# A change to a kernel

A Trainium2 kernel in raw Bass. Each change is traced through the code before it is run; then its result is given, and at the end why.

## The inputs

From the reference program:

~~~python
kernel_name = 'mk_cond_seq_d2_seqx_r2_d04e05'
~~~

The reference program's inputs, by name, type and shape:

~~~text
x: float32 [2, 2048, 512]
itok_B_34_63: int32 [2]
fside_Bx16xSxS_0: float32 [2, 16, 2048, 2048]
condB_theta: float32 [2]
condB_phi: float32 [2]
mask_Bx1xSxS_bk0: bool [2, 1, 2048, 2048]
L0_cond_W_ada: float32 [512, 1024]
L0_cond_b_ada: float32 [1024]
L0_cond_Wq: float32 [512, 512]
L0_cond_bq: float32 [512]
L0_cond_Wk: float32 [512, 512]
L0_cond_bk: float32 [512]
L0_cond_Wv: float32 [512, 512]
L0_cond_bv: float32 [512]
L0_cond_Wo: float32 [512, 512]
L0_cond_bo: float32 [512]
L0_cond_W1: float32 [512, 2048]
L0_cond_b1: float32 [2048]
L0_cond_W2: float32 [2048, 512]
L0_cond_b2: float32 [512]
L0_cond_g2: float32 [512]
L0_cond_beta2: float32 [512]
~~~

## The kernel

This version passes the check below. Parts that the changes do not touch are left out, as marked.

~~~python
import math
from contextlib import ExitStack
import numpy as np
import concourse.bass as bass
from concourse import mybir
F32 = mybir.dt.float32
F32R = mybir.dt.float32r
BF16 = mybir.dt.bfloat16
U8 = mybir.dt.uint8
I32 = mybir.dt.int32
ALU = mybir.AluOpType
ACT = mybir.ActivationFunctionType
AXIS_X = mybir.AxisListType.X
P = 128
B, S, D, F = 2, 2048, 512, 2048
H = 16
DH = D // H
DB = D // P
FB = F // P
TOK = 512
QT = TOK // P
NS = S // TOK
NU = B * NS
KB = S // P
EPS = 1e-5
MASKED = -3.0e38
R = 2 * QT
TRIPS = B * S // (R * P) * H
QSCALE = 1.0 / math.sqrt(DH)
NUM_STEPS, RESCALE = 100.0, 4000.0
# ... lines 31 to 33 left out
ROUNDER = 1.5 * 2.0**23
SIN_MAX = 3.1415925
def chain(eng, sem, base):
    count = [0]
    def link(ins):
        count[0] += 1
        ins.then_inc(sem, 1)
        eng.wait_ge(sem, base + count[0])
    link.count = count
    return link
class Streams:
    EARLY = 2
    def __init__(self, nc, sem, ctx):
        with ExitStack() as rounded:
            self.keys = rounded.enter_context(nc.sbuf_tensor("keys", [P, 2, S], F32R))
            self.queries = rounded.enter_context(nc.sbuf_tensor("queries", [P, 2, TOK], F32R))
        self.keys_again = ctx.enter_context(nc.sbuf_tensor("keys_again", [P, 2, S], F32))
        self.queries_again = ctx.enter_context(nc.sbuf_tensor("queries_again", [P, 2, TOK], F32))
        self.ring = ctx.enter_context(nc.sbuf_tensor("ring", [P, R, S], F32))
        self.penb = ctx.enter_context(nc.sbuf_tensor("penb", [P, R, S], BF16))
# ... lines 54 to 56 left out
        self.q_in = [sem(f"q_in{i}") for i in range(2)]
        self.masked = sem("masked")
class Stored:
    def __init__(self, groups, values, xm, pen, per_tile):
        self.groups, self.values, self.xm, self.pen, self.per_tile = groups, values, xm, pen, per_tile
    def all_groups(self, eng):
        for s in self.groups:
            eng.wait_ge(s, 16 + NU * self.per_tile)
        eng.wait_ge(self.values, 16 + NU * 16)
    def first_values(self, eng):
        eng.wait_ge(self.values, 16 + NS * 16)
def of_head(rows, b, h):
    group, member = b * DB + h // 4, h % 4
    return rows[bass.ds(group, 1)].rearrange("o (r m) n -> (o m) r n", m=4)[bass.ds(member, 1)].rearrange("o r n -> (o r) n")
PE_MASKED = 192
POOL_MASKED = S - PE_MASKED
def phase_a(nc, sem, streams, side, x, timestep, mask, theta, phi, W_ada, b_ada, Wq, bq, Wk, bk, Wv, bv, freqs,
            q_rows, k_rows, v_heads, xm_scratch, pen_scratch, ident, trig):
    with ExitStack() as ctx:
        def sb(name, shape, dt=F32):
            return ctx.enter_context(nc.sbuf_tensor(name, shape, dt))
# ... lines 78 to 112 left out
        bankT = [ctx.enter_context(nc.psum_tensor(f"a_T{i}", [P, TOK], F32)) for i in range(4)]
        bankG = [ctx.enter_context(nc.psum_tensor(f"a_G{i}", [P, TOK], F32)) for i in range(4)]
# ... lines 115 to 147 left out
        NG = 3 * DB
        STORES = 2 * 64
        PREFETCHED = Streams.EARLY + 2
        TURN_AFTER = 8
        LN_LINKS, PART_LINKS = 4, 2 * DB
        def by_dim(columns):
            return columns.rearrange("p (h d) -> p d h", d=DH)
        def first_tile(u):
            return isinstance(u, int) and u == 0
        def last_tile(u):
            return isinstance(u, int) and u == NU - 1
        block = ctx.enter_context(nc.Block())
        @block.gpsimd
        def _(pool):
            nc.gpsimd.memset(ident[:], 0.0).then_inc(const_ready, 1)
            pool.wait_ge(const_ready, 1)
            nc.gpsimd.affine_select(out=ident[:], in_=ident[:], compare_op=ALU.not_equal, fill=1.0,
                                    base=0, pattern=[[-1, P]], channel_multiplier=1).then_inc(const_ready, 1)
            pool.wait_ge(streams.bias_in[0], 16)
            pool.wait_ge(streams.pen_in[0], 16)
            ring, penb = streams.ring, streams.penb
            nc.gpsimd.tensor_tensor(ring[:, 0, 0:POOL_MASKED], ring[:, 0, 0:POOL_MASKED], penb[:, 0, 0:POOL_MASKED], ALU.add).then_inc(streams.masked, 1)
        @block.sync
        def _(sp):
            def row(v, n):
                return v.rearrange("(o n) -> o n", o=1).to_broadcast([P, n])
# ... lines 174 to 188 left out
            def store_xm(v):
                sp.wait_ge(xm_ready, v + 1)
                sp.dma_start(xm_scratch[bass.ds(v, 1)].rearrange("u p n -> (u p) n"),
                             xm.rearrange("p t n -> p (t n)")).then_inc(xm_stored, 16)
            def attention_tile(j):
                sp.dma_start(streams.ring[:, j, :], side[0, j * P:(j + 1) * P, :]).then_inc(streams.bias_in[j], 16)
                sp.dma_start(streams.penb[:, j, :], pen_scratch[0, :, j * S:(j + 1) * S]).then_inc(streams.pen_in[j], 16)
            def attention_head():
                sp.wait_ge(stored[0], 16 + NS * STORES)
                sp.wait_ge(pen_stored, 16 + 16)
                sp.dma_start(streams.keys[:, 0, :].bitcast(F32), of_head(k_rows, 0, 0)).then_inc(streams.k_in, 16)
                sp.dma_start(streams.queries[:, 0, :].bitcast(F32), of_head(q_rows, 0, 0)[:, 0:TOK]).then_inc(streams.q_in[0], 16)
            def store_pen(u):
                sp.wait_ge(pen_ready, u * QT + QT)
                sp.dma_start(pen_scratch[bass.ds(u, 1)].rearrange("u p n -> (u p) n"),
                             pen.rearrange("p t n -> p (t n)")).then_inc(pen_stored, 16)
            def tile(u):
                b, s = u // NS, u % NS
                for g in range(2 * DB):
# ... lines 208 to 215 left out
                    i = g % 4
                    to = k_rows if g < DB else q_rows
                    parts = (part_hi, part_lo, part_lo, part_hi) if g < DB else (part_hi, part_lo, part_hi, part_lo)
                    for n, part in enumerate(parts):
                        sp.dma_start(to[bass.ds(b * DB + i, 1), n * P:(n + 1) * P, bass.ds(s * TOK, TOK)].rearrange("o r n -> (o r) n"),
                                     part[:, i, :].bitcast(F32)).then_inc(stored[i], 16)
                if not last_tile(u):
# ... lines 223 to 233 left out
        def _(act):
            def load_x(u):
                act.dma_start(xin, x[bass.ds(u, 1)].rearrange("u (t p) n -> p (u t) n", p=P)).then_inc(x_in, 16)
            def load_mask(u):
                act.dma_start(mask_in, mask[bass.ds(u, 1)].rearrange("u (t p) n -> p (u t) n", p=P)).then_inc(mask_ld, 16)
            def permute(w, loaded):
                nc.scalar.copy(w[:].rearrange("p c (i d h) -> p (c i) d h", d=DH, h=4),
                               loaded.rearrange("p c (i h d) -> p (c i) d h", d=DH, h=4)).then_inc(by_dim_ready, 1)
            def spread(v):
                act.wait_ge(var_ready, v + 1)
                nc.scalar.activation(std[:], mean_var[:, :, 1], ACT.Sqrt, bias=eps_a[:]).then_inc(std_ready, 1)
            def store_values(u):
                b, s = u // NS, u % NS
                act.wait_ge(proj_used, u * NG + NG + 4)
                act.dma_start(v_heads[bass.ds(b * H, H), :, bass.ds(s * QT * DH, QT * DH)].rearrange("h p n -> p h n"),
                              v_out.rearrange("p h t d -> p h (t d)")).then_inc(v_stored, 16)
            def copy_turned(v):
                for c in range(DB):
                    act.wait_ge(xt_psum, v * DB + c + 1 + 4)
                    if not first_tile(v):
                        if c < DB - 1:
                            act.wait_ge(xt_free, (v - 1) * (DB - 1) + c + 1)
                        else:
                            act.wait_ge(proj_ready, v * NG)
                    nc.scalar.copy(xT[:, c, :], bankT[c][:]).then_inc(xt_ready, 1)
            def penalty(u, t):
                if t == 0:
                    act.wait_ge(mask_ld, u * 16 + 16)
                    act.wait_ge(pen_stored, u * 16 + 16)
                nc.scalar.activation(pen[:, t, :], mask_in[:, t, :], ACT.Copy, scale=MASKED).then_inc(pen_ready, 1)
# ... lines 264 to 300 left out
        def _(dve):
# ... lines 302 to 327 left out
            def ln_link(ins, v, n):
                ins.then_inc(ln_chain, 1)
                dve.wait_ge(ln_chain, v * LN_LINKS + n)
# ... lines 331 to 361 left out
            def of_batch(rows, v):
                if isinstance(v, int):
                    return rows[:, v // NS, :]
                return rows[:, bass.ds(v // NS, 1), :].rearrange("p o n -> p (o n)")
            def modulation(b):
                dve.wait_ge(ada_ready, 2 * b + (1 if b == 0 else 2))
                nc.vector.scalar_tensor_tensor(out=scale1[:, b, :], in0=bankG[2 * b][:], scalar=1.0,
                                               in1=b_ada_all[:, 0:D], op0=ALU.add, op1=ALU.add).then_inc(ada_used, 1)
                dve.wait_ge(ada_ready, 2 * b + (2 if b == 0 else 3))
                nc.vector.tensor_tensor(shift[:, b, :], bankG[2 * b + 1][:], b_ada_all[:, D:2 * D], ALU.add).then_inc(ada_used, 1)
# ... lines 372 to 409 left out
            def modulation(b):
                for half_ in range(2):
                    for c in range(DB):
                        last = nc.tensor.matmul(bankG[2 * b + half_][:], emb_wide[:, 2 * c + b, :],
                                                w_ada[:, c, half_ * D:(half_ + 1) * D], start=(c == 0), stop=(c == DB - 1))
                    last.then_inc(ada_ready, 1)
            def turn(v):
                pe.wait_ge(xm_ready, v + 1)
                for c in range(DB):
                    for t in range(QT):
                        last = nc.tensor.transpose(bankT[c][:, t * P:(t + 1) * P], xm[:, t, c * P:(c + 1) * P], ident[:])
                    last.then_inc(xt_psum, 1)
# ... lines 422 to 457 left out
class Programs:
    def __init__(self, sync, gpsimd, scalar, vector, tensor, left=None):
        self.sync, self.gpsimd, self.scalar, self.vector, self.tensor = sync, gpsimd, scalar, vector, tensor
        self.left = left
class Left:
    def __init__(self, ring, penb, probT, keys, queries, values, scores, bankT, bank_ctx,
                 masked, scored, added, exp_done, turned, pv_done, ctx_copied, ctx_stored, SCORED0, TURNED0, PV0):
        self.ring, self.penb, self.probT = ring, penb, probT
        self.keys, self.queries, self.values = keys, queries, values
        self.scores, self.bankT, self.bank_ctx = scores, bankT, bank_ctx
        self.masked, self.scored, self.added, self.exp_done, self.turned = masked, scored, added, exp_done, turned
        self.pv_done, self.ctx_copied, self.ctx_stored = pv_done, ctx_copied, ctx_stored
        self.SCORED0, self.TURNED0, self.PV0 = SCORED0, TURNED0, PV0
def phase_b(nc, sem, ctx, streams, stored, PREFETCHED, side, q_rows, k_rows, v_heads, pen_scratch, ctx_scratch, ident, sums_all, low_all):
    CH = 2
    CW = S // CH
    N = 512
    QR = KB // 4
    GROUPS = B * S // (R * P)
    NT = TRIPS * R
    UNITS = TRIPS * 2
    assert QR * P == N
    def sb(name, shape, dt=F32):
        return ctx.enter_context(nc.sbuf_tensor(name, shape, dt))
    ring, penb = streams.ring, streams.penb
    keys, queries = streams.keys, streams.queries
    values = sb("values", [P, 2, KB, DH])
    low_part = sb("low_part", [P, R])
    low = sb("low", [P, R])
# ... lines 487 to 489 left out
    scores = [ctx.enter_context(nc.psum_tensor(f"scores{i}", [P, CW], F32)) for i in range(CH)]
    bankT = [ctx.enter_context(nc.psum_tensor(f"b_T{i}", [P, N], F32)) for i in range(3)]
    bank_ctx = ctx.enter_context(nc.psum_tensor("bank_ctx", [P, TOK], F32))
    bias_in, pen_in, k_in, q_in, masked = streams.bias_in, streams.pen_in, streams.k_in, streams.q_in, streams.masked
    v_in = [sem(f"v_in{i}") for i in range(2)]
    identb_ready = sem("identb_ready")
    scored = sem("scored")
    added = sem("added")
    low_kept = sem("low_kept")
    exp_done = sem("exp_done")
    turned = sem("turned")
    out_act = sem("out_act")
    out_dve = sem("out_dve")
    pv_done = sem("pv_done")
    ctx_copied = sem("ctx_copied")
    ctx_stored = sem("ctx_stored")
    SCORED0, TURNED0, PV0 = 2 * R * CH, 4 * R, 2
    def turn_bank(t, n):
        return bankT[(0, 1, 2, 0)[n] if t % 2 == 0 else (2, 1, 0, 2)[n]]
    def sync(sp):
        def load_head(b, pair, h, first):
            it = (b * (GROUPS // B) + pair) * H + h
            for j in range(R):
                i, hh, qt = it * R + j, j // QT, j % QT
                if known(it) and j < PREFETCHED:
                    continue
                if known(it):
                    after_first_stage(sp, j)
                else:
                    sp.wait_ge(turned, i * 4 + 4)
                sp.dma_start(ring[:, j, :], side[bass.ds(b * H + h, 1), bass.ds((pair * R + j) * P, P), :].rearrange("o q k -> (o q) k")).then_inc(bias_in[j], 16)
                if first:
                    sp.dma_start(penb[:, j, :], pen_scratch[bass.ds(b * NS + pair * 2 + hh, 1), :, qt * S:(qt + 1) * S].rearrange("o p n -> (o p) n")).then_inc(pen_in[j], 16)
                if j == 0:
                    sp.wait_ge(scored, it * R * CH + R * CH)
                    sp.dma_start(keys[:, bass.ds(it % 2, 1), :].rearrange("p o n -> p (o n)").bitcast(F32),
                                 of_head(k_rows, b, h)).then_inc(k_in, 16)
                if qt == 0:
                    sp.wait_ge(scored, it * R * CH + (R + QT * (1 + hh)) * CH)
                    sp.dma_start(queries[:, hh, :].bitcast(F32),
                                 of_head(q_rows, b, h)[:, bass.ds((pair * 2 + hh) * TOK, TOK)]).then_inc(q_in[hh], 16)
        def after_first_stage(sp, j):
            if j == PREFETCHED:
                sp.wait_ge(stored.pen, 16 + NU * 16)
                sp.wait_ge(stored.xm, NU * 16)
            if j == R - 1:
                stored.all_groups(sp)
        def load_group(b, pair):
            load_head(b, pair, 0, True)
            with sp.Fori(1, H) as h:
                load_head(b, pair, h, False)
        load_group(0, 0)
        with sp.Fori(1, GROUPS) as g:
            load_group(g // (GROUPS // B), g % (GROUPS // B))
    def gpsimd(pool):
        def mask(g, h, j):
            pool.wait_ge(bias_in[j], (g * H + h) * 16 + 16)
            pool.wait_ge(pen_in[j], g * 16 + 16)
            nc.gpsimd.tensor_tensor(ring[:, j, 0:POOL_MASKED], ring[:, j, 0:POOL_MASKED], penb[:, j, 0:POOL_MASKED], ALU.add).then_inc(masked, 1)
        for j in range(1, R):
            mask(0, 0, j)
        with pool.Fori(1, H) as h:
            for j in range(R):
                mask(0, h, j)
        with pool.Fori(1, GROUPS) as g:
            with pool.Fori(0, H) as h:
                for j in range(R):
                    mask(g, h, j)
    def known(v):
        return isinstance(v, int)
    def live(number, count):
        return not known(number) or 0 <= number < count
    def need(eng, s, v):
        if not known(v) or v > 0:
            eng.wait_ge(s, v)
    def trips(eng, step, after):
        for j in range(R):
            step(0, j)
        with eng.Fori(1, TRIPS) as it:
            for j in range(R):
                step(it, j)
        after(-1)
        for j in range(R):
            step(TRIPS, j)
            after(j)
    def closing(it, j):
        return it * 2 - 2 if j < QT else it * 2 - 1
    def column(all_tiles, it, j):
        if known(it):
            return all_tiles[:, it, j:j + 1]
        return all_tiles[:, bass.ds(it, 1), j:j + 1].rearrange("p o n -> p (o n)")
    def vector(dve, after):
        nc.vector.tensor_copy(identb[:], ident[:]).then_inc(identb_ready, 1)
        def copy_quarter(it, j, n, lag):
            t, k = it * R + j - lag, (j - lag) % R
            hh, q = k // QT, k % QT
            if known(t) and t == 0 and n == 2:
                stored.all_groups(dve)
            if live(t, NT):
                dve.wait_ge(turned, TURNED0 + t * 4 + n + 1)
                if q == 0 and n == 2:
                    dve.wait_ge(pv_done, PV0 - 1 + (it * 2 if j == 2 else it * 2 + 1))
                nc.vector.tensor_copy(probT[:, hh, QR * n:QR * (n + 1), q * P:(q + 1) * P],
                                      turn_bank(k, n)[:].rearrange("p (c q) -> p c q", c=QR)).then_inc(out_dve, 1)
        def add(it, j, c):
            i = it * R + j
            if live(i, NT):
                dve.wait_ge(scored, SCORED0 + i * CH + c + 1)
                if c == 0:
                    dve.wait_ge(masked, i + 1)
                else:
                    dve.wait_ge(added, i * CH + c)
                    if j == 0:
                        need(dve, low_kept, it)
# ... lines 604 to 609 left out
        def step(it, j):
            add(it, j, 0)
            copy_quarter(it, j, 3, 3)
            add(it, j, 1)
            copy_quarter(it, j, 2, 2)
        trips(dve, step, after)
    def scalar(act, after):
        def load_values(it, hh):
            batch, h = it // (TRIPS // B), it % H
            act.dma_start(values[:, hh, :, :].rearrange("p k d -> p (k d)"),
                          v_heads[bass.ds(batch * H + h, 1)].rearrange("o p n -> (o p) n")).then_inc(v_in[hh], 16)
        act.sem_inc(ctx_stored, 16)
        stored.first_values(act)
        load_values(0, 0)
        load_values(0, 1)
        def step(it, j):
            i = it * R + j
            if live(i - 1, NT):
                k, trip = (j - 1) % R, it if j else it - 1
                act.wait_ge(added, i * CH)
                if j == 0:
                    nc.scalar.copy(low_all[:, bass.ds(trip, 1), :].rearrange("p o n -> p (o n)"), low[:]).then_inc(low_kept, 1)
                nc.scalar.activation(ring[:, k, :], ring[:, k, :], ACT.Exp, bias=low[:, k:k + 1], scale=-1.0,
                                     accum_out=column(sums_all, trip, k)).then_inc(exp_done, 1)
            if live(i - 2, NT):
# ... lines 635 to 638 left out
                for n in (0, 1):
                    act.wait_ge(turned, TURNED0 + (i - 2) * 4 + n + 1)
                    if q == 0 and n == 0:
                        act.wait_ge(pv_done, PV0 - 1 + (it * 2 if j == 2 else it * 2 + 1))
# ... lines 643 to 645 left out
            if j % QT == 1 and live(unit, UNITS):
                act.wait_ge(pv_done, PV0 + unit + 1)
                act.wait_ge(ctx_stored, unit * 16 + 16)
                nc.scalar.copy(ctxp[:], bank_ctx[:]).then_inc(ctx_copied, 1)
                if not known(it) or it < TRIPS:
                    load_values(it, hh)
            if j % QT == 2 and live(unit, UNITS):
                trip = it - 1
                act.wait_ge(ctx_copied, unit + 1)
                act.dma_start(ctx_scratch[bass.ds((trip // H) * 2 * H + hh * H + trip % H, 1)].rearrange("o p n -> (o p) n"),
                              ctxp[:]).then_inc(ctx_stored, 16)
        trips(act, step, after)
    def tensor(pe, after):
        pe.sem_inc(scored, SCORED0)
        pe.sem_inc(turned, TURNED0)
        pe.sem_inc(pv_done, PV0)
        pe.wait_ge(identb_ready, 1)
        def score(it, j, c):
            i, hh, q = it * R + j, j // QT, j % QT
            if live(i, NT):
                if j == 0 and c == 0:
                    pe.wait_ge(k_in, it * 16 + 16)
                if q == 0 and c == 0:
                    pe.wait_ge(q_in[hh], it * 16 + 16)
                need(pe, added, i * CH + c - 1)
            for n in range(CW // N):
                if n == CW // N - 1:
                    free_before_turn(it, j, c)
                if live(i, NT):
                    last = nc.tensor.matmul(scores[c][:, n * N:(n + 1) * N], queries[:, hh, q * P:(q + 1) * P],
                                            keys[:, bass.ds(it % 2, 1), c * CW + n * N:c * CW + (n + 1) * N].rearrange("p o n -> p (o n)"),
                                            start=True, stop=not (c == CH - 1 and n == CW // N - 1))
            if live(i, NT):
                if c == CH - 1:
                    pe.wait_ge(pen_in[j], (it // H) * 16 + 16)
                    last = nc.tensor.matmul(scores[c][:, CW - PE_MASKED:CW], identb[:], penb[:, j, POOL_MASKED:S],
                                            start=False, stop=True)
                last.then_inc(scored, 1)
        def free_before_turn(it, j, c):
            t = it * R + j - 2
            if live(t, NT):
                if c == 0:
                    pe.wait_ge(exp_done, t + 1)
                else:
                    need(pe, out_dve, t * 2 - 1)
        def turn(it, j, n):
# ... lines 692 to 705 left out
            if live(t, NT):
                last.then_inc(turned, 1)
        def weighed(it, j):
            unit = it * 2 - 2 if j < 2 else it * 2 - 1 if j < 6 else it * 2
            return (j - 2) % QT, unit, 1 if 2 <= j < 6 else 0
        def copied_before_weigh(it, j):
            n, unit, hh = weighed(it, j)
            if live(unit, UNITS):
                pe.wait_ge(out_act if n < 2 else out_dve, (unit * QT + QT - 1) * 2 + n % 2 + 1)
        def weigh(it, j):
            n, unit, hh = weighed(it, j)
            if live(unit, UNITS) and n == 0:
                pe.wait_ge(v_in[hh], it * 16 if j == 2 else it * 16 + 16)
                need(pe, ctx_copied, unit)
            for c in range(4):
                if live(unit, UNITS):
                    last = nc.tensor.matmul(bank_ctx[DH * c:DH * (c + 1), :], values[:, hh, QR * n + c, :],
                                            probT[:, hh, QR * n + c, :], start=(n == 0), stop=(n == 3))
            if live(unit, UNITS) and n == 3:
                last.then_inc(pv_done, 1)
        def step(it, j):
            score(it, j, 0)
            score(it, j, 1)
            turn(it, j, 0)
            turn(it, j, 1)
            weigh(it, j)
            turn(it, j, 2)
            turn(it, j, 3)
        trips(pe, step, after)
    return Programs(sync, gpsimd, scalar, vector, tensor,
                    Left(ring, penb, probT, streams.keys_again, streams.queries_again, values, scores, bankT, bank_ctx,
                         masked, scored, added, exp_done, turned, pv_done, ctx_copied, ctx_stored, SCORED0, TURNED0, PV0))
def phase_c(nc, sem, ctx, left, ctx_scratch, xm_scratch, Wo, bo, W1, b1, W2, b2, g2, beta2, out, ident, trig, sums_all, low_all,
            recip_scratch):
    CH = 2
    LAST = (TRIPS - 1) * R
    LAST_BY_TILE = 4
    def sb(name, shape, dt=F32):
        return ctx.enter_context(nc.sbuf_tensor(name, shape, dt))
    def f32(place):
        return place if place.dtype == F32 else place.bitcast(F32)
    def places(block, first, count):
        return f32(block[:, first:first + count, :]).rearrange("p r n -> p (r n)")
    ring, penb = left.ring, left.penb
    w1 = ring[:, 0:4, :]
    w2 = places(ring, 4, 4).rearrange("p (f n) -> p f n", n=D)
    wo = f32(left.keys[:, 0, :]).rearrange("p (c n) -> p c n", n=D)
    parts = places(penb, 0, 4).rearrange("p (a k n) -> p a k n", a=2, n=TOK)
    xm_in = places(penb, 4, 2).rearrange("p (t n) -> p t n", n=D)
    per_row = places(penb, 6, 1).rearrange("p (a n) -> p a n", n=TOK)
    g2_all, beta2_all = places(penb, 7, 1)[:, 0:D], places(penb, 7, 1)[:, D:2 * D]
    bo_all, b2_all = (left.queries[:, i, :] for i in range(2))
    first_parts = [parts[:, 0], parts[:, 1]] + [ring[:, i, :].rearrange("p (k n) -> p k n", n=TOK) for i in range(2)]
    first_wide = per_row.rearrange("p a (t n) -> p a t n", t=QT)
    early, late_half = (left.probT[:, i].rearrange("p k n -> p (k n)") for i in range(2))
    ctxT = early[:, 0:DB * TOK].rearrange("p (c n) -> p c n", n=TOK)
    x2 = early[:, DB * TOK:3 * DB * TOK].rearrange("p (a t n) -> p a t n", a=2, n=D)
    hn = early[:, 3 * DB * TOK:4 * DB * TOK].rearrange("p (t n) -> p t n", n=D)
    hT = late_half[:, 0:2 * DB * TOK].rearrange("p (a c n) -> p a c n", a=2, n=TOK)
    hidden = late_half[:, 2 * DB * TOK:3 * DB * TOK].rearrange("p (f n) -> p f n", n=TOK)
    y = late_half[:, 3 * DB * TOK:4 * DB * TOK].rearrange("p (t n) -> p t n", n=D)
    spare = f32(left.keys[:, 1, :])
    gate = spare[:, 0:2 * TOK].rearrange("p (a n) -> p a n", n=TOK)
    rot_a = spare[:, 2 * TOK:4 * TOK].rearrange("p (a n) -> p a n", n=D)
    rot_b = left.values[:].rearrange("p a k d -> p (a k d)").rearrange("p (a n) -> p a n", n=D)
    b1_col = sb("b1_col", [P, FB])
    b1_scaled = sb("b1_scaled", [P, FB])
    eps_c = sb("eps_c", [P, 1])
    cosines = sb("cosines", [P, B, 2])
    sines = sb("sines", [P, B, 2])
    stats = sb("stats_c", [P, QT, 6])
    mean_var = sb("mean_var_c", [P, QT, 2])
    std = sb("std_c", [P, QT])
    rstd = sb("rstd_c", [P, QT])
    acc = [bank[:] for bank in left.bankT] + [left.bank_ctx[:]]
    fore = [left.scores[0][:, i * TOK:(i + 1) * TOK] for i in range(2)]
    up = [left.scores[1][:, i * TOK:(i + 1) * TOK] for i in range(2)]
    first_fore = fore + up
    vec_in = sem("vec_in")
    wo_in, w1_in, w2_in = sem("wo_in"), sem("w1_in"), sem("w2_in")
    consts_ready = sem("consts_ready")
    bo_in = sem("bo_in")
    first_ld = [sem(f"first_ld{i}") for i in range(DB)]
    wide_ready = sem("wide_ready")
    wide_turned = sem("wide_turned")
    part_ld, xm_ld = [sem(f"part_ld{i}") for i in range(2)], sem("xm_ld")
    halved = sem("halved")
    summed = sem("summed")
    recip_chain = sem("recip_chain")
    recip_ready = sem("recip_ready")
    recip_turned = sem("recip_turned")
    recip_copied = sem("recip_copied")
    recip_stored = [sem(f"recip_stored{i}") for i in range(2)]
    ctxT_ready = sem("ctxT_ready")
    wo_done = sem("wo_done")
    x2_ready = sem("x2_ready")
    first_chain, first_var, first_std, first_hn = sem("first_chain"), sem("first_var"), sem("first_std"), sem("first_hn")
    c_chain = sem("c_chain")
    residual_ready = sem("residual_ready")
    c_var, c_std = sem("c_var"), sem("c_std")
    hn_ready = sem("hn_ready")
    h_turned = sem("h_turned")
    hT_ready = sem("hT_ready")
    up_done = sem("up_done")
    gate_ready = sem("gate_ready")
    hid_ready = sem("hid_ready")
    down_done = sem("down_done")
    acc_read = sem("acc_read")
    rotated = sem("rotated")
    y_ready = sem("y_ready")
    y_stored = [sem(f"y_stored{i}") for i in range(2)]
    def need(eng, s, v):
        if not isinstance(v, int) or v > 0:
            eng.wait_ge(s, v)
    def of(buffer, u):
        return buffer[:, bass.ds(u % 2, 1)].rearrange("p o t n -> p (o t) n")
    GROUPS = TRIPS // H
    GC = H * R
    def of_groups(all_tiles, first, count):
        return all_tiles[:, first * H:(first + count) * H, :].rearrange("p t r -> p (t r)")
    def supertiles(eng, ffn, front, late):
        for f in range(FB + 2):
            ffn(0, f)
            front(1, f)
        for f in range(FB + 2):
            ffn(1, f)
            front(2, f)
            late(0, f)
        with eng.Fori(2, NU - 1) as u:
            for f in range(FB + 2):
                ffn(u, f)
                front(u + 1, f)
                late(u - 1, f)
        for f in range(FB + 2):
            ffn(NU - 1, f)
            late(NU - 2, f)
        for t in range(QT):
            late(NU - 1, t)
    def nothing(u, f):
        return
    def sync(sp):
        def row(v):
            return v.rearrange("(o n) -> o n", o=1).to_broadcast([P, D])
        def after_scores(j):
            sp.wait_ge(left.scored, left.SCORED0 + (LAST + j + 1) * CH)
            sp.wait_ge(left.masked, LAST + j + 1)
        def after_turns(j):
            sp.wait_ge(left.turned, left.TURNED0 + (LAST + j + 1) * 4)
        def load_parts(to, v, c, signal):
            for k in range(4):
                sp.dma_start(to[DH * k:DH * (k + 1)],
                             ctx_scratch[bass.ds(v * H + 4 * c + k, 1)].rearrange("o (g d) q -> d (o g) q", d=DH)).then_inc(signal, 16)
        def load_per_row(to, group, half, c, signal):
            sp.dma_start(to, recip_scratch[bass.ds(group * H + 4 * c, 4), bass.ds(half * TOK, TOK)]
                         .rearrange("h (o n) -> h o n", o=1).to_broadcast([4, DH, TOK])).then_inc(signal, 16)
        def load_xm(v):
            sp.dma_start(xm_in, xm_scratch[bass.ds(v, 1)].rearrange("o p (t n) -> p (o t) n", n=D)).then_inc(xm_ld, 16)
        def load_w1(c):
            sp.dma_start(w1[:, c, :], W1[c * P:(c + 1) * P, :]).then_inc(w1_in, 16)
        def load_w2(c):
            sp.dma_start(w2[:, 4 * c:4 * c + 4, :], W2.rearrange("(c p) n -> p c n", p=P)[:, 4 * c:4 * c + 4, :]).then_inc(w2_in, 16)
        sp.dma_start(b1_col[:], b1.rearrange("(c p) -> p c", p=P), allow_slow_non_contiguous=True).then_inc(vec_in, 16)
        sp.wait_ge(left.scored, left.SCORED0 + LAST * CH)
        sp.dma_start(wo, Wo.rearrange("(c p) n -> p c n", p=P)).then_inc(wo_in, 16)
        sp.wait_ge(left.ctx_stored, 16 + 2 * H * 16)
        after_scores(1)
        load_parts(first_parts[0], 0, 0, first_ld[0])
        after_turns(0)
        load_parts(first_parts[2], 0, 2, first_ld[2])
        after_scores(3)
        load_parts(first_parts[1], 0, 1, first_ld[1])
        sp.dma_start(bo_all, row(bo)).then_inc(bo_in, 16)
        after_turns(1)
        load_parts(first_parts[3], 0, 3, first_ld[3])
        after_scores(5)
        load_xm(0)
        for c in (2, 3):
            after_turns(c)
            load_w1(c)
        after_scores(7)
        sp.dma_start(b2_all, row(b2)).then_inc(vec_in, 16)
        sp.dma_start(g2_all, row(g2)).then_inc(vec_in, 16)
        sp.dma_start(beta2_all, row(beta2)).then_inc(vec_in, 16)
        for c in range(4):
            after_turns(4 + c)
            load_w2(c)
        for c in range(2):
            sp.wait_ge(ctxT_ready, 3 + c)
            load_w1(c)
        def load(v):
            sp.wait_ge(left.ctx_stored, 16 + (v // 2 + 1) * (2 * H * 16))
            for c in range(DB):
                sp.wait_ge(ctxT_ready, v * DB + c - 1)
                load_parts(parts[:, c % 2], v, c, part_ld[c % 2])
                load_per_row(per_row[:, c % 2], v // 2, v % 2, c, part_ld[c % 2])
            sp.wait_ge(x2_ready, v * QT)
            load_xm(v)
        sp.wait_ge(recip_stored[0], 16)
        load(1)
        sp.wait_ge(recip_stored[1], 16)
        with sp.Fori(2, NU) as v:
            load(v)
    def gpsimd(pool):
        def add_parts(place, v, c):
            nc.gpsimd.tensor_tensor(place[:, 0:2, :], place[:, 0:2, :], place[:, 2:4, :], ALU.add).then_inc(halved, 1)
            pool.wait_ge(halved, v * DB + c + 1)
            nc.gpsimd.tensor_tensor(place[:, 0, :], place[:, 0, :], place[:, 1, :], ALU.add).then_inc(summed, 1)
        def context(v, c):
            pool.wait_ge(part_ld[c % 2], (v - 1) * 160 + (c // 2) * 80 + 80)
            add_parts(parts[:, c % 2], v, c)
            pool.wait_ge(summed, v * DB + c + 1)
            if c == 0:
                pool.wait_ge(wo_done, v * QT)
            nc.gpsimd.tensor_tensor(ctxT[:, c, :], parts[:, c % 2, 0, :], per_row[:, c % 2], ALU.mult).then_inc(ctxT_ready, 1)
        def finish(u, t):
            pool.wait_ge(rotated, u * QT + t + 1)
            nc.gpsimd.tensor_tensor(rot_a[:, t % 2, :], rot_a[:, t % 2, :], rot_b[:, t % 2, :], ALU.add).then_inc(y_ready, 1)
            pool.wait_ge(y_ready, u * QT + t + 1)
            pool.dma_start(out[bass.ds(u, 1), t * P:(t + 1) * P, :].rearrange("o p n -> (o p) n"),
                           rot_a[:, t % 2, :]).then_inc(y_stored[t % 2], 16)
        for c in range(DB):
            pool.wait_ge(first_ld[c], 64)
            add_parts(first_parts[c], 0, c)
        pool.wait_ge(first_hn, QT)
        for c in range(DB):
            context(1, c)
        def between(v):
            context(v, 0)
            context(v, 1)
            finish(v - 2, 0)
            finish(v - 2, 1)
            context(v, 2)
            finish(v - 2, 2)
            context(v, 3)
            finish(v - 2, 3)
        with pool.Fori(2, NU) as v:
            between(v)
        for u in (NU - 2, NU - 1):
            for t in range(QT):
                finish(u, t)
        for i in range(2):
            pool.wait_ge(y_stored[i], NU * QT // 2 * 16)
    def keep_rows(act, recip_rows, first, count, n):
        act.wait_ge(recip_turned, n)
        nc.scalar.copy(of_groups(low_all, first, count), recip_rows[:, first * GC:(first + count) * GC]).then_inc(recip_copied, 1)
        act.wait_ge(recip_copied, n)
        act.dma_start(recip_scratch[first * H:(first + count) * H, :].rearrange("(g h) (j q) -> (h j) g q", h=H, q=P),
                      of_groups(low_all, first, count).rearrange("p (g q) -> p g q", q=P)).then_inc(recip_stored[n - 1], 16)
    def widen(act, c):
        act.wait_ge(recip_ready, 1)
        need(act, wide_turned, c - 1)
        nc.scalar.copy(first_wide[:, c % 2].rearrange("p t (h d) -> p t h d", d=DH),
                       sums_all[:, 4 * c:4 * c + 4, 0:QT].rearrange("p h (t o) -> p t h o", o=1).to_broadcast([P, QT, 4, DH])).then_inc(wide_ready, 1)
    def scalar_between(act, j):
        if j == 0:
            widen(act, 0)
            widen(act, 1)
        if j == 3:
            keep_rows(act, up[0], 0, 1, 1)
            widen(act, 2)
            widen(act, 3)
    def scalar(act):
        for t in range(QT):
            act.wait_ge(first_var, t + 1)
            nc.scalar.activation(std[:, t:t + 1], mean_var[:, t, 1:2], ACT.Sqrt, bias=eps_c[:]).then_inc(first_std, 1)
        for c in range(DB):
            act.wait_ge(h_turned, c + 1)
            nc.scalar.copy(hT[:, 0, c, :], acc[c]).then_inc(hT_ready, 1)
        def front(v, f):
            if isinstance(v, int) and v == 1 and f == 4:
                keep_rows(act, fore[0], 1, GROUPS - 1, 2)
            if f == 10:
                act.wait_ge(c_var, v)
                nc.scalar.activation(std[:], mean_var[:, :, 1], ACT.Sqrt, bias=eps_c[:]).then_inc(c_std, 1)
            if FB - DB <= f < FB:
                c = f - (FB - DB)
                act.wait_ge(h_turned, v * DB + c + 1)
                nc.scalar.copy(hT[:, bass.ds(v % 2, 1), c, :].rearrange("p o n -> p (o n)"), fore[c % 2]).then_inc(hT_ready, 1)
        def ffn(u, f):
            if isinstance(u, int) and u == 0 and f == 0:
                act.wait_ge(consts_ready, 1)
            if f < FB:
                act.wait_ge(up_done, u * FB + f + 1)
                act.wait_ge(hid_ready, u * FB + f + 3)
                nc.scalar.activation(gate[:, f % 2, :], up[f % 2], ACT.Sigmoid, scale=1.702,
                                     bias=b1_scaled[:, f:f + 1]).then_inc(gate_ready, 1)
        supertiles(act, ffn, front, nothing)
    def divisors(dve, undefined, first, count, n):
        cols = slice(first * GC, (first + count) * GC)
        sums = of_groups(sums_all, first, count)
        nc.vector.tensor_scalar(undefined[:, cols], of_groups(low_all, first, count), 2.0, 0.0, ALU.mult, ALU.mult)
        nc.vector.reciprocal(sums, sums).then_inc(recip_chain, 1)
        dve.wait_ge(recip_chain, n)
        nc.vector.tensor_tensor(sums, sums, undefined[:, cols], ALU.add).then_inc(recip_ready, 1)
    def vector_between(dve, j):
        if j == -1:
            dve.wait_ge(left.added, TRIPS * R * CH)
            divisors(dve, fore[1], 0, 1, 1)
    def vector(dve):
        LINKS = 6
        def first_front():
            def link(ins):
                count[0] += 1
                ins.then_inc(first_chain, 1)
                dve.wait_ge(first_chain, count[0])
            count = [0]
            def context(c):
                dve.wait_ge(summed, c + 1)
                dve.wait_ge(wide_turned, c + 1)
                nc.vector.tensor_tensor(ctxT[:, c, :], first_fore[c], first_parts[c][:, 0, :], ALU.mult).then_inc(ctxT_ready, 1)
            nc.vector.memset(eps_c[:], EPS)
            for b in range(B):
                for k in range(2):
                    nc.vector.tensor_copy(sines[:, b, k:k + 1], trig[:, 8 + 2 * k + b:9 + 2 * k + b])
                    nc.vector.tensor_copy(cosines[:, b, k:k + 1], trig[:, 12 + 2 * k + b:13 + 2 * k + b])
            dve.wait_ge(left.pv_done, left.PV0 + 2 * TRIPS - 1)
            for c in range(DB):
                context(c)
            dve.wait_ge(bo_in, 16)
            dve.wait_ge(xm_ld, 16)
            for t in range(QT):
                last = nc.vector.tensor_tensor(xm_in[:, t, :], xm_in[:, t, :], bo_all, ALU.add)
            link(last)
            dve.wait_ge(vec_in, 64)
            nc.vector.tensor_scalar(b1_scaled[:], b1_col[:], 1.702, None, ALU.mult).then_inc(consts_ready, 1)
            for t in range(QT):
                dve.wait_ge(wo_done, t + 1)
                nc.vector.tensor_tensor(x2[:, 0, t, :], first_fore[t], xm_in[:, t, :], ALU.add).then_inc(x2_ready, 1)
                dve.wait_ge(x2_ready, t + 1)
                dve.nop(nofuse=True)
                link(nc.vector.bn_stats(stats[:, t, :], x2[:, 0, t, :]))
                dve.nop(nofuse=True)
                nc.vector.bn_aggr(mean_var[:, t, :], stats[:, t, :]).then_inc(first_var, 1)
                dve.wait_ge(first_std, t + 1)
                link(nc.vector.reciprocal(rstd[:, t:t + 1], std[:, t:t + 1]))
                link(nc.vector.tensor_scalar(hn[:, t, :], x2[:, 0, t, :], mean_var[:, t, 0:1], rstd[:, t:t + 1], ALU.subtract, ALU.mult))
                link(nc.vector.tensor_tensor(hn[:, t, :], hn[:, t, :], g2_all, ALU.mult))
                nc.vector.tensor_tensor(hn[:, t, :], hn[:, t, :], beta2_all, ALU.add).then_inc(first_hn, 1)
        def first_residual(t):
            nc.vector.tensor_tensor(x2[:, 0, t, :], x2[:, 0, t, :], b2_all, ALU.add).then_inc(residual_ready, 1)
        def front(v, f):
            def link(ins, n):
                ins.then_inc(c_chain, 1)
                dve.wait_ge(c_chain, v * LINKS + n)
            x2_v = of(x2, v)
            if isinstance(v, int) and v == 1 and f in (2, 3, 9, 13):
# ... lines 1052 to 1091 left out
        def ffn(u, f):
            if f < FB:
                dve.wait_ge(gate_ready, u * FB + f + 1)
                dve.wait_ge(down_done, u * FB + f + 1)
                nc.vector.scalar_tensor_tensor(out=hidden[:, f % 4, :], in0=up[f % 2], scalar=b1_col[:, f:f + 1],
                                               in1=gate[:, f % 2, :], op0=ALU.add, op1=ALU.mult).then_inc(hid_ready, 1)
            if isinstance(u, int) and u == 0 and f == FB + 1:
                dve.wait_ge(residual_ready, QT)
            if f == FB + 1 and not (isinstance(u, int) and u == NU - 1):
                dve.wait_ge(down_done, u * FB + FB + 4)
                for t in range(QT):
                    add_rest(u, t)
        def add_rest(u, t):
            nc.vector.tensor_tensor(y[:, t, :], acc[t], of(x2, u)[:, t, :], ALU.add).then_inc(acc_read, 1)
        def late(u, t):
            if t < QT:
                if isinstance(u, int) and u == NU - 1:
                    dve.wait_ge(down_done, u * FB + FB - LAST_BY_TILE + t + 5)
                    add_rest(u, t)
                dve.wait_ge(acc_read, u * QT + t + 5)
                need(dve, y_stored[t % 2], u * 32 + (t // 2) * 16)
                pairs = y[:, t, :].rearrange("p (n k e) -> p n k e", k=2, e=2)
                to_a = rot_a[:, t % 2, :].rearrange("p (n k e) -> p n k e", k=2, e=2)
                to_b = rot_b[:, t % 2, :].rearrange("p (n k e) -> p n k e", k=2, e=2)
                for k in range(2):
                    cos_k = cosines[:, bass.ds(u // NS, 1), k:k + 1].rearrange("p o n -> p (o n)")
                    sin_k = sines[:, bass.ds(u // NS, 1), k:k + 1].rearrange("p o n -> p (o n)")
                    nc.vector.tensor_scalar(to_a[:, :, k, :], pairs[:, :, k, :], cos_k, None, ALU.mult)
                    nc.vector.tensor_scalar(to_b[:, :, k, 0], pairs[:, :, k, 1], sin_k, None, ALU.mult)
                    last = nc.vector.tensor_scalar(to_b[:, :, k, 1], pairs[:, :, k, 0], sin_k, -1.0, ALU.mult, ALU.mult)
                last.then_inc(rotated, 1)
# ... lines 1123 to 1127 left out
    def turn_recip(pe, recip_rows, first, count, n):
        pe.wait_ge(recip_ready, n)
        for g in range(first, first + count):
            last = nc.tensor.transpose(recip_rows[:, g * GC:(g + 1) * GC], of_groups(sums_all, g, 1), ident[:])
        last.then_inc(recip_turned, 1)
    def tensor_between(pe, j):
        if j == 2:
            turn_recip(pe, up[0], 0, 1, 1)
        if j in (2, 4):
            if j == 4:
                pe.wait_ge(recip_copied, 1)
            for c in (j - 2, j - 1):
                pe.wait_ge(wide_ready, c + 1)
                for t in range(QT):
                    last = nc.tensor.transpose(first_fore[c][:, t * P:(t + 1) * P], first_wide[:, c % 2, t, :], ident[:])
                last.then_inc(wide_turned, 1)
    def tensor(pe):
        def first_wo(t):
            for c in range(DB):
                last = nc.tensor.matmul(first_fore[t], ctxT[:, c, t * P:(t + 1) * P], wo[:, c, :], start=(c == 0), stop=(c == DB - 1))
            last.then_inc(wo_done, 1)
        def first_turn(t):
            pe.wait_ge(first_hn, t + 1)
            for c in range(DB):
                last = nc.tensor.transpose(acc[c][:, t * P:(t + 1) * P], hn[:, t, c * P:(c + 1) * P], ident[:])
                if t == QT - 1:
                    last.then_inc(h_turned, 1)
# ... lines 1155 to 1179 left out
        def ffn(u, f):
# ... lines 1181 to 1183 left out
            if f < FB:
                pe.wait_ge(hid_ready, u * FB + f + 3)
                for c in range(DB):
                    last = nc.tensor.matmul(up[f % 2], w1[:, c, f * P:(f + 1) * P], hT[:, bass.ds(u % 2, 1), c, :].rearrange("p o n -> p (o n)"),
                                            start=(c == 0), stop=(c == DB - 1))
                last.then_inc(up_done, 1)
# ... lines 1190 to 1210 left out
        first_wo(2)
        pe.wait_ge(left.ctx_copied, 2 * TRIPS)
        first_turn(0)
        first_wo(3)
# ... lines 1215 to 1218 left out
def build(nc, a, out):
    q_rows = nc.dram_tensor("q_rows", (B * DB, 4 * P, S), F32, kind="Internal").ap()
    k_rows = nc.dram_tensor("k_rows", (B * DB, 4 * P, S), F32, kind="Internal").ap()
    v_heads = nc.dram_tensor("v_heads", (B * H, P, KB * DH), F32, kind="Internal").ap()
    xm_scratch = nc.dram_tensor("xm_scratch", (NU, P, QT * D), F32, kind="Internal").ap()
    pen_scratch = nc.dram_tensor("pen_scratch", (NU, P, QT * S), BF16, kind="Internal").ap()
    recip_scratch = nc.dram_tensor("recip_scratch", (TRIPS, R * P), F32, kind="Internal").ap()
    ctx_scratch = nc.dram_tensor("ctx_scratch", (NU * H, P, TOK), F32, kind="Internal").ap()
    with ExitStack() as ctx:
        def sem(name):
            return ctx.enter_context(nc.semaphore(name))
        ident = ctx.enter_context(nc.sbuf_tensor("ident", [P, P], F32))
        sums_all = ctx.enter_context(nc.sbuf_tensor("sums_all", [P, TRIPS, R], F32))
        low_all = ctx.enter_context(nc.sbuf_tensor("low_all", [P, TRIPS, R], F32))
        trig = ctx.enter_context(nc.sbuf_tensor("trig", [P, 16], F32))
        streams = Streams(nc, sem, ctx)
        stored, prefetched = phase_a(nc, sem, streams, a["fside_Bx16xSxS_0"], a["x"], a["itok_B_34_63"], a["mask_Bx1xSxS_bk0"], a["condB_theta"], a["condB_phi"],
                a["L0_cond_W_ada"], a["L0_cond_b_ada"], a["L0_cond_Wq"], a["L0_cond_bq"], a["L0_cond_Wk"], a["L0_cond_bk"],
                a["L0_cond_Wv"], a["L0_cond_bv"], a["freqs"], q_rows, k_rows, v_heads, xm_scratch, pen_scratch,
                ident, trig)
        attention = phase_b(nc, sem, ctx, streams, stored, prefetched, a["fside_Bx16xSxS_0"], q_rows, k_rows, v_heads, pen_scratch, ctx_scratch, ident, sums_all, low_all)
        final = phase_c(nc, sem, ctx, attention.left, ctx_scratch, xm_scratch, a["L0_cond_Wo"], a["L0_cond_bo"], a["L0_cond_W1"],
                        a["L0_cond_b1"], a["L0_cond_W2"], a["L0_cond_b2"], a["L0_cond_g2"], a["L0_cond_beta2"], out, ident, trig,
                        sums_all, low_all, recip_scratch)
        scalar_between, vector_between, tensor_between = final.left
        block = ctx.enter_context(nc.Block())
        @block.sync
        def _(sp):
            attention.sync(sp)
            final.sync(sp)
        @block.gpsimd
        def _(pool):
            attention.gpsimd(pool)
            final.gpsimd(pool)
        @block.scalar
        def _(act):
            attention.scalar(act, lambda j: scalar_between(act, j))
            final.scalar(act)
        @block.vector
        def _(dve):
            attention.vector(dve, lambda j: vector_between(dve, j))
            final.vector(dve)
        @block.tensor
        def _(pe):
            attention.tensor(pe, lambda j: tensor_between(pe, j))
            final.tensor(pe)
_VECTORS = ["itok_B_34_63", "condB_theta", "condB_phi"] + ["L0_cond_" + n for n in
            ("W_ada", "b_ada", "Wq", "bq", "Wk", "bk", "Wv", "bv", "Wo", "bo", "W1", "b1", "W2", "b2", "g2", "beta2")]
def kernel(**inputs):
# ... lines 1268 to 1278 left out
    aps = {n: nc.dram_tensor(f"in_{n}", v.shape, _mybir.dt.from_np(v.dtype), kind="ExternalInput").ap() for n, v in arrays.items()}
    out = nc.dram_tensor("out_0", (NU, TOK, D), _mybir.dt.float32, kind="ExternalOutput").ap()
# ... lines 1281 to 1284 left out
~~~

## The check

Each version is built for the chip and then run in the instruction-level simulator with its race detector on. The run must end, and the outputs must be finite and agree with the reference within bounds. A version can fail by a data race, a semaphore race, a deadlock, NaN or inf, wrong values, a read of memory that it has not written, or a refusal by the build. The simulator fills memory that was never written with NaN and refuses most reads of bytes that still belong to an earlier tile.

## Change 1, to the kernel above

~~~diff
--- before.py
+++ after.py
@@ -843,18 +843,22 @@
             late(NU - 1, t)
     def nothing(u, f):
         return
+    def is_scored(eng, j):
+        eng.wait_ge(left.scored, left.SCORED0 + (LAST + j + 1) * CH)
+        eng.wait_ge(left.masked, LAST + j + 1)
+    def is_turned(eng, j):
+        eng.wait_ge(left.turned, left.TURNED0 + (LAST + j + 1) * 4)
+    def load_parts(eng, to, v, c, signal):
+        for k in range(4):
+            eng.dma_start(to[DH * k:DH * (k + 1)],
+                         ctx_scratch[bass.ds(v * H + 4 * c + k, 1)].rearrange("o (g d) q -> d (o g) q", d=DH)).then_inc(signal, 16)
     def sync(sp):
         def row(v):
             return v.rearrange("(o n) -> o n", o=1).to_broadcast([P, D])
         def after_scores(j):
-            sp.wait_ge(left.scored, left.SCORED0 + (LAST + j + 1) * CH)
-            sp.wait_ge(left.masked, LAST + j + 1)
+            is_scored(sp, j)
         def after_turns(j):
-            sp.wait_ge(left.turned, left.TURNED0 + (LAST + j + 1) * 4)
-        def load_parts(to, v, c, signal):
-            for k in range(4):
-                sp.dma_start(to[DH * k:DH * (k + 1)],
-                             ctx_scratch[bass.ds(v * H + 4 * c + k, 1)].rearrange("o (g d) q -> d (o g) q", d=DH)).then_inc(signal, 16)
+            is_turned(sp, j)
         def load_per_row(to, group, half, c, signal):
             sp.dma_start(to, recip_scratch[bass.ds(group * H + 4 * c, 4), bass.ds(half * TOK, TOK)]
                          .rearrange("h (o n) -> h o n", o=1).to_broadcast([4, DH, TOK])).then_inc(signal, 16)
@@ -867,16 +871,7 @@
         sp.dma_start(b1_col[:], b1.rearrange("(c p) -> p c", p=P), allow_slow_non_contiguous=True).then_inc(vec_in, 16)
         sp.wait_ge(left.scored, left.SCORED0 + LAST * CH)
         sp.dma_start(wo, Wo.rearrange("(c p) n -> p c n", p=P)).then_inc(wo_in, 16)
-        sp.wait_ge(left.ctx_stored, 16 + 2 * H * 16)
-        after_scores(1)
-        load_parts(first_parts[0], 0, 0, first_ld[0])
-        after_turns(0)
-        load_parts(first_parts[2], 0, 2, first_ld[2])
-        after_scores(3)
-        load_parts(first_parts[1], 0, 1, first_ld[1])
         sp.dma_start(bo_all, row(bo)).then_inc(bo_in, 16)
-        after_turns(1)
-        load_parts(first_parts[3], 0, 3, first_ld[3])
         after_scores(5)
         load_xm(0)
         for c in (2, 3):
@@ -896,7 +891,7 @@
             sp.wait_ge(left.ctx_stored, 16 + (v // 2 + 1) * (2 * H * 16))
             for c in range(DB):
                 sp.wait_ge(ctxT_ready, v * DB + c - 1)
-                load_parts(parts[:, c % 2], v, c, part_ld[c % 2])
+                load_parts(sp, parts[:, c % 2], v, c, part_ld[c % 2])
                 load_per_row(per_row[:, c % 2], v // 2, v % 2, c, part_ld[c % 2])
             sp.wait_ge(x2_ready, v * QT)
             load_xm(v)
@@ -923,6 +918,15 @@
             pool.wait_ge(y_ready, u * QT + t + 1)
             pool.dma_start(out[bass.ds(u, 1), t * P:(t + 1) * P, :].rearrange("o p n -> (o p) n"),
                            rot_a[:, t % 2, :]).then_inc(y_stored[t % 2], 16)
+        pool.wait_ge(left.ctx_stored, 16 + 2 * H * 16)
+        is_scored(pool, 1)
+        load_parts(pool, first_parts[0], 0, 0, first_ld[0])
+        is_scored(pool, 3)
+        load_parts(pool, first_parts[1], 0, 1, first_ld[1])
+        is_turned(pool, 0)
+        load_parts(pool, first_parts[2], 0, 2, first_ld[2])
+        is_turned(pool, 1)
+        load_parts(pool, first_parts[3], 0, 3, first_ld[3])
         for c in range(DB):
             pool.wait_ge(first_ld[c], 64)
             add_parts(first_parts[c], 0, c)
~~~

### Trace

1. The diff, hunk by hunk.
   - Hunk 1 lifts `after_scores`, `after_turns` and `load_parts` to `is_scored`, `is_turned` and `load_parts(eng, ...)`. It touches semaphores `scored`, `masked`, `turned` and DRAM `ctx_scratch`.
   - Hunk 2 removes from SP the wait on `ctx_stored`, `after_scores(1)`, `after_turns(0)`, `after_scores(3)`, `after_turns(1)` and four `load_parts` calls. It leaves `bo_all` directly after `wo`.
   - Hunk 3 passes `sp` to `load_parts` in `load(v)`.
   - Hunk 4 puts the wait on `ctx_stored`, four readiness waits and the four loads on the Pool queue, before `add_parts`. It touches `penb` slots 0-3, `ring` slots 0-1 and `first_ld[0..3]`.

2. Constants. QT = 4, R = 8, H = 16, CH = 2, and TRIPS = 4096/1024*16 = 64. LAST = 63*8 = 504. SCORED0 = 2*8*2 = 32, TURNED0 = 32. The last trip is it = 63, tiles 504 to 511.

3. Hunk 1: are the thresholds unchanged? `is_scored(eng, j)` waits `scored` for 32 + (505+j)*2 and `masked` for 505+j. `is_turned` waits for 32 + (505+j)*4. Both are the former formulas, and `LAST` and `CH` come from the top of `phase_c`. All the names are defined before `sync` and `gpsimd` are called. Nothing changes here but the engine argument.

4. Hunk 4, first destinations. `parts = places(penb, 0, 4)` viewed with a=2, so `first_parts[0]` is penb slots 0-1 and `first_parts[1]` is slots 2-3. The readers of slots 0-1 are Pool's own mask and PE's identity matmul in `score`. `is_scored(pool, 1)` covers both: it waits for `masked`, and `last.then_inc(scored, 1)` sits on that identity matmul for c = 1. `is_scored(pool, 3)` does the same for slots 2-3.

5. `first_parts[2]` and `first_parts[3]` are ring slots 0 and 1. The last use of a slot is the turn of tile 504 or 505, and `is_turned(pool, 0)` and `is_turned(pool, 1)` wait for those. Exp writes the slot before the turn reads it. These destinations are free when written.

6. Hunk 4, source and progress. `ctx_stored` is met at 16 + 512 = 528, the 32 stores of the first group, done long before trip 63. Pool reaches this wait after its last `mask` has been issued, and PE and ACT need nothing more from Pool to finish tiles 504 to 511. Each load adds 4*16 = 64 to its `first_ld[c]`, and `pool.wait_ge(first_ld[c], 64)` asks for exactly that. A plain fp32 DMA from the Pool queue is an ordinary SWDGE copy; no cast is involved. No cycle shows.

7. Hunk 2: which waits went with the removed loads, and what else stood behind them? `wo` goes to `left.keys[:, 0, :]`. Trip 63 uses `it % 2` = 1, so slot 0 was last read in trip 62, and the remaining `sp.wait_ge(left.scored, left.SCORED0 + LAST * CH)` = 32 + 1008 = 1040 covers tiles 0 to 503. That one is sound.

8. The next line is now `sp.dma_start(bo_all, row(bo)).then_inc(bo_in, 16)`. `bo_all` is `left.queries[:, 0, :]`, and `Left` received `streams.queries_again`. In `Streams`, `keys` and `queries` are allocated inside `with ExitStack() as rounded`, which closes, and `keys_again` and `queries_again` are allocated next with the same shapes and 4-byte element size. So `queries_again[:, 0, :]` is the memory of `queries[:, 0, :]`.

9. Who still reads `queries[:, 0, :]` in trip 63? In `score`, `hh = j // QT`, so j = 0, 1, 2, 3 (tiles 504 to 507) use `queries[:, hh, q * P:(q + 1) * P]` with hh = 0 as the stationary operand, in both c = 0 and c = 1. The last such read ends with `scored` = 32 + 508*2 = 1048. Before the change, `after_scores(3)` waited for precisely 1048 on SP ahead of `bo_all`. Now the only wait in phase C ahead of it is 1040.

10. Could an earlier wait on the SP queue supply the missing order? The tail of `load_head` for it = 63:
    - `queries` with hh = 1 waits for `scored` 63*16 + (8+8)*2 = 1040.
    - The ring load for j = 7 waits for `turned` at 511*4 + 4 = 2048, that is 32 + 504*4, so the turn of tile 503.
    - The turn code is partly left out, but `free_before_turn` has `t = it * R + j - 2`, so tile 503 belongs to step (63, 1). At that point PE has scored tiles 504 and 505 at most by program order.
    - Tiles 506 and 507, steps j = 2 and 3, come after it. The other waits on SP ahead of it do not reach them.
    No printed wait orders the `bo` write after the reads of tiles 506 and 507.

11. Is there an order the other way, with those matmuls held until the load lands? `score` waits on `k_in`, `q_in`, `added`, `pen_in` and the exp and copy counts, never on `bo_in`. `bo_in` is awaited by DVE alone, in `first_front`. So the DMA write of 512 fp32 per partition into `queries` slot 0 and the PE reads of columns 256-511 of that slot are unordered, and they do overlap in time: SP is released as trip 63 starts its third tile, and a DMA needs roughly 2 µs while the steps continue. Finding: a race on SBUF, with scores computed from `bo` as its consequence.

12. Remaining places. `load_xm(0)` writes penb slots 4-5 after `after_scores(5)`. `load_w1(2)` and `load_w1(3)` write ring slots 2 and 3 after `after_turns(2)` and `after_turns(3)`. `b2_all` is `queries` slot 1 and comes after `after_scores(7)`. All keep their waits. `load(v)` in hunk 3 has its own `ctx_stored` wait, 528 for v = 1, so SP losing the earlier one costs nothing.

13. Weighing. The Pool side is sound: its destinations, its source and its counts are all covered. The fault is the `bo_all` load, left behind without `after_scores(3)`. The detector should report the unordered write to `queries` slot 0 against the matmuls of tiles 506 and 507. Wrong attention rows would only be a later consequence. The forecast is a data race.

Verdict before the run: it fails with a data race (chance of passing: 4 in 100).

### Result

The version failed with a data race.

~~~text
RaceCondition: Single-core race (core 0)
WRITE(queries_again) without proper synchronization with prior op READ(queries) which is PE instruction #13127, but this WRITE is only synchronized with PE instructions through #13123. The current op is SDMA packets on HWDGE queue of SP (qSPDynamicHW) engines 0,1,2,3,4,5,6,7,8,9,10,11,12,13,14,15 (#1021 on engine 0).
Prior Instruction I-4283 :  PE Matmult wait:S[out_dve]>=R[PE_tmp_4132] out=[dt.float32@scores1_set+512:[[1024, 128], [1, 512]]] in=[dt.float32r@keys_set:R[PE_tmp_4173][[4096, 128], [1, 512]], dt.float32r@queries_set+256:[[1024, 128], [1, 128]]] start_tensor_calc=True stop_tensor_calc=False tile_size=(128, 128) tile_position=(0, 0) 
Current Instruction I-1604 :  SP DMACopy out=[dt.float32@queries_again_set:[[1024, 128], [1, 512]]] in=[dt.float32@in_L0_cond_bo_set:[[0, 128], [1, 512]]] queue=qSPDynamicHW mode=Copy oob_is_err=True cce_op=AluOpType.bypass single_packet=False ant_dge_precooked=True  update:S[bo_in]+=16
~~~

## Trying a fix

Steps 8 to 10 found it. SP's `WRITE(queries_again)`, I-1604 with `bo_in`, is unordered after PE's I-4283, which reads `queries_set+256`: tile 506's columns. SP must wait until `scored` covers tile 507; `after_scores(3)` directly before `bo_all` supplies that and leaves the parts on Pool.

~~~diff
--- before.py
+++ after.py
@@ -872,4 +872,5 @@
         sp.wait_ge(left.scored, left.SCORED0 + LAST * CH)
         sp.dma_start(wo, Wo.rearrange("(c p) n -> p c n", p=P)).then_inc(wo_in, 16)
+        after_scores(3)
         sp.dma_start(bo_all, row(bo)).then_inc(bo_in, 16)
         after_scores(5)
~~~

The wait asks for `scored` 1048, which follows every read of `queries` slot 0 by tiles 504 to 507. It adds no cycle: PE finishes those tiles without `bo_in`, and SP waits for tile 509 next anyway. The remaining risk is a fault in the Pool loads that the first stop hid, though their destinations, `first_ld` counts and later overwrites through `ctxT_ready` all look ordered. A pass is likely. Chance of passing: 93 in 100.

The patched version passed the check.

The run confirms that `after_scores(3)` ahead of `bo_all` closes the reported race, and with it the four part loads pass on Pool; the patched version was not run on a chip. The patch cures the fault and keeps the change. Only the `bo` load and what follows it on SP are held, until tile 507 is scored and masked. The printed code shows no second place to mend.

## Why change 1 failed

A DMA into memory that aliases an earlier tensor must be ordered after other engines' last accesses to the bytes it writes, by a wait ahead of it on its issuing queue, be it direct or through a chain of other waits. Before the change, SP's program order gave this: `after_scores(3)`, written for `first_parts[1]`, also stood ahead of `bo_all`. The rule comes from the code; the Trainium skill's page "Trainium Architecture — The Big Picture" adds that unsynchronised access by parallel engines is a real hazard. On a chip, `bo` could overwrite queries still to be used (not run).

The trace in hindsight. The forecast was right, by the real cause. Steps 9 and 10 decided it and hold. Recounted, 1040, 1048, 2048 and 528 all hold. Steps 5 and 10 lean on the partly left-out `turn`, through `free_before_turn`. Step 11's "they do overlap in time" is a timing estimate; the message shows missing order only. It also settles the aliasing of step 8. The patched version, which keeps the Pool loads, supports steps 4 to 6.

To carry over. When a block of loads is moved to another engine's queue, list each wait that goes with it and check every instruction left behind in the old queue that used that wait, especially a DMA into memory that aliases an earlier tensor.
